# A change to a kernel

A Trainium2 kernel in raw Bass. Each change is traced through the code before it is run; then its result is given, and at the end why.

## The inputs

From the reference program:

~~~python
kernel_name = 'mk_xattn_seq_d1_seqx_r4_1aaac0'
~~~

The reference program's inputs, by name, type and shape:

~~~text
x: float32 [2, 512, 1024]
ctx_4096: float32 [2, 1024, 1024]
mask_BxS2_bf1: bool [2, 1024]
L0_xattn_Wq: float32 [1024, 1024]
L0_xattn_Wout: float32 [1024, 1024]
L0_xattn_ln_gamma: float32 [1024]
L0_xattn_ln_beta: float32 [1024]
~~~

## The kernel

This version passes the check below. Parts that the changes do not touch are left out, as marked.

~~~python
import numpy as np
import concourse.bass as bass
from concourse import mybir
F32 = mybir.dt.float32
F32R = mybir.dt.float32r
BF16 = mybir.dt.bfloat16
U8 = mybir.dt.uint8
ALU = mybir.AluOpType
ACT = mybir.ActivationFunctionType
BATCH, S, HID = 2, 512, 1024
T = 1024
HD = 32
P = 128
HPG = P // HD
GROUPS = HID // P
STEPS = GROUPS * BATCH
TOK = BATCH * S
TOK_TILES = TOK // P
KCH = HID // P
# ... lines 20 to 30 stand in the diff
FIRST_DIRECT = min(set(range(TT)) - set(POOL_TILES))
DVE_T = 32
STACKED = 6 * 16
M_ITEMS = HPG * ST
WOUT_BLOCKS = HID // P
SUMS_AT = (2, 5, 7)
LAST_SUMS_AT = (2, 3, 4)
PROJECTED = [0, 2, 1, 3] + list(range(4, STEPS))
def keys(a):
    return [("keys", a, 0)]
def maxima(a, *items):
    return [("max", a, i) for i in items]
def wout(o):
    return [("wout", 0, o)]
def bias(a):
    return [("bias", a, 0)]
FIRST_STEP = [
# ... lines 48 to 54 left out
    (maxima(2, 0), bias(1) + maxima(2, 1, 2, 3)),
]
STEP = [
# ... lines 58 to 63 left out
    ([], maxima(2, 0) + bias(1)),
    (maxima(2, 1), maxima(2, 2, 3)),
]
def is_first(n):
    return isinstance(n, int) and n == 0
def items_of(n):
    items = [([i for i in with_01 if n + i[1] < STEPS], [i for i in with_23 if n + i[1] < STEPS])
             for with_01, with_23 in (FIRST_STEP if n == 0 else STEP)]
    if n == STEPS - 2:
        items[TT - 1] = (wout(0), wout(1))
    if n == STEPS - 1:
        items = [([], []) for _ in range(TT)]
        for o, tt in zip(range(2, WOUT_BLOCKS), (1, 2, 3, 5, 6, 7)):
            items[tt] = ([], wout(o))
    return items
# ... lines 79 to 85 stand in the diff
              with_group(5, 12, 3), with_group(6, 15, 1), [("bias", 0), ("keys", 1)]]
# ... lines 87 to 93 stand in the diff
def vector_freed(n):
    return BEFORE_1 + PER_STEP * (n - 1)
VECTOR_FREED_LAST = vector_freed(STEPS - 2) + vector_items(items_of(STEPS - 2))
VECTOR_FREED_ALL = VECTOR_FREED_LAST + vector_items(items_of(STEPS - 1))
LAST_PARITY = (STEP_PARITY + len(flat(items_of(STEPS - 2)))) % 2
def build(nc, x, ctx, mask, wq, wout, gamma, beta, out):
    def sb(name, shape, dt):
        return nc.alloc_sbuf_tensor(name, shape, dt)
    ident = sb("ident", [P, P], F32)
    ones = sb("ones", [P, HD], F32)
    QA = sb("QA", [P, STEPS, S], F32)
    R = sb("R", [P, RING * HPG * (T + S)], F32R)
    KSZ, QSZ = HPG * T, HPG * S
    q_at = {2: RING * KSZ, 3: RING * KSZ + QSZ, 1: RING * KSZ + 2 * QSZ, 0: RING * KSZ + 3 * QSZ}
    KS = [R[:, r * KSZ:(r + 1) * KSZ].rearrange("p (h t) -> p h t", h=HPG) for r in range(RING)]
    QS = [R[:, q_at[r]:q_at[r] + QSZ].rearrange("p (h s) -> p h s", h=HPG) for r in range(RING)]
    XTh = [R[:, at:at + KCH * S].rearrange("p (k s) -> p k s", k=KCH) for at in (KSZ, 3 * KSZ)]
    XTl = [R[:, at:at + KCH * S].rearrange("p (k s) -> p k s", k=KCH) for at in (2 * KSZ, q_at[2])]
    KTh = sb("KTh", [P, T], F32R)
    KTl = sb("KTl", [P, T], F32R)
    WTh = [KTh[:, :], R[:, q_at[1]:q_at[1] + HID]]
    WTl = [KTl[:, :], R[:, q_at[1] + HID:q_at[1] + 2 * HID]]
    WOh = [R[:, at:at + GROUPS * S].rearrange("p (g n) -> p g n", n=S) for at in (0, 2 * KSZ)]
    WOl = [R[:, at:at + GROUPS * S].rearrange("p (g n) -> p g n", n=S) for at in (KSZ, q_at[1])]
    AH = [at.rearrange("p (g n) -> p g n", g=GROUPS) for at in (R[:, q_at[2]:q_at[2] + HID], KTh[:, :])]
    AL = [at.rearrange("p (g n) -> p g n", g=GROUPS) for at in (R[:, q_at[2] + HID:q_at[2] + 2 * HID], KTl[:, :])]
    C = [sb(f"C{r}", [P, TT, P], F32) for r in range(RING)]
    WR = [C[i][:, :, :].rearrange("p a c -> p (a c)") for i in range(2)]
    YT = [C[3][:, 4 * i:4 * i + 4, :].rearrange("p a c -> p (a c)") for i in range(2)]
    PR = sb("PR", [P, RING, HPG, S], F32)
    XS = PR[:, :, :, :].rearrange("p a b c -> p (a b c)").rearrange("p (t c) -> p t c", t=TOK_TILES)
    acc = sb("acc", [P, HPG, S], F32)
    WS = [acc[:, 2 * g:2 * g + 2, :].rearrange("p a b -> p (a b)") for g in range(2)]
    QTh = sb("QTh", [P, S], F32R)
    QTl = sb("QTl", [P, S], F32R)
# ... lines 129 to 143 stand in the diff
    veps = sb("veps", [P, TOK_TILES], F32)
    sd = sb("sd", [P, TOK_TILES], F32)
# ... lines 146 to 152 stand in the diff
    SM = nc.alloc_psum_tensor("SM", [P, S], F32)
# ... lines 154 to 162 stand in the diff
    xt_ready, y_ready, xt_split = sem("xt_ready"), sem("y_ready"), sem("xt_split")
    w_in = [sem(f"w_in{g}") for g in range(2)]
    wt_ready, wt_hi, wt_lo, q_done, q_copied = sem("wt_ready"), sem("wt_hi"), sem("wt_lo"), sem("q_done"), sem("q_copied")
# ... lines 166 to 173 stand in the diff
    gate = sem("gate")
    pv_done, pv_copied, sums_done, rsum_done, attn_done = (
        sem("pv_done"), sem("pv_copied"), sem("sums_done"), sem("rsum_done"), sem("attn_done"))
    wo_in = [sem(f"wo_in{g}") for g in range(2)]
    wo_ready, wo_hi = sem("wo_ready"), sem("wo_hi")
    xr_in = [sem(f"xr_in{q}") for q in range(2)]
    ah_done, al_done, o_ready, o_added = sem("ah_done"), sem("al_done"), sem("o_ready"), sem("o_added")
    out_in = [sem(f"out_in{q}") for q in range(2)]
    ctx_v = ctx.rearrange("b (t p) (g c) -> p b t g c", p=P, c=P)
    xt_v = x.rearrange("b (t p) c -> p (b t) c", p=P)
    out_v = out.rearrange("b (t p) c -> p (b t) c", p=P)
# ... lines 185 to 190 stand in the diff
        @block.sync
        def _(sp):
            def load_values(r, b, g):
                sp.dma_start(C[r][:, :, :], ctx_v[:, b, :, bass.ds(g, 1), :].rearrange("p t a c -> p t (a c)")).then_inc(c_in[r], 16)
            def load_wq(par, g):
                sp.dma_start(WS[par], wq_v[:, bass.ds(g, 1), :].rearrange("p a c -> p (a c)")).then_inc(w_in[par], 16)
            for t in range(ST):
# ... lines 198 to 200 left out
            for t in range(ST, TOK_TILES):
# ... lines 202 to 205 left out
            def key_rows(r, h):
                own = slice(h * HD, (h + 1) * HD)
                sp.dma_start(KS[r][0:HD, h, :].bitcast(F32), KTh[own, :].bitcast(F32)).then_inc(stack_in[h], 16)
                sp.dma_start(KS[r][HD:2 * HD, h, :].bitcast(F32), KTl[own, :].bitcast(F32)).then_inc(stack_in[h], 16)
                sp.dma_start(KS[r][2 * HD:3 * HD, h, :].bitcast(F32), KTh[own, :].bitcast(F32)).then_inc(stack_in[h], 16)
            def query_rows(r, h):
                own = slice(h * HD, (h + 1) * HD)
                sp.dma_start(QS[r][0:HD, h, :].bitcast(F32), QTh[own, :].bitcast(F32)).then_inc(stack_in[h], 16)
                sp.dma_start(QS[r][HD:2 * HD, h, :].bitcast(F32), QTh[own, :].bitcast(F32)).then_inc(stack_in[h], 16)
                sp.dma_start(QS[r][2 * HD:3 * HD, h, :].bitcast(F32), QTl[own, :].bitcast(F32)).then_inc(stack_in[h], 16)
# ... lines 216 to 221 left out
            def stack(n, u):
                queries_split(n)
                keys_split(n)
                for h in range(HPG):
                    key_rows(u % RING, h)
# ... lines 227 to 244 stand in the diff
            for h in range(HPG):
                query_rows(0, h)
            with sp.Fori(1, GROUPS // 2 - 1) as i:
                for g in range(2):
                    next_wq(g, 2 * i + g)
            bias_rows(0, 0)
            sp.wait_ge(q_done, BATCH * GROUPS - 1)
# ... lines 252 to 254 left out
            queries_split(1)
            sp.wait_ge(q_done, BATCH * GROUPS)
            for h in range(2):
                query_rows(1, h)
# ... lines 259 to 267 stand in the diff
            def step(n, u, g, values, stacks, bias):
                if values:
                    sp.wait_ge(pv_done, n)
                    load_values((u + 3) % RING, (u + 3) % BATCH, g)
                if stacks:
                    stack(n + 2, u + 2)
                if bias:
                    bias_rows(n + 1, u + 1)
            with sp.Fori(0, LOOPS) as j:
                for u in range(1, RING + 1):
                    step(RING * j + u, u, 2 * j + (u + 3) // BATCH, True, True, True)
            for n in APART:
                if n == STEPS - 2:
# ... lines 281 to 283 left out
                step(n, n % RING, (n + 3) // BATCH, n + 3 < STEPS, n + 2 < STEPS, n + 1 < STEPS)
# ... lines 285 to 288 left out
            sp.wait_ge(sums_done, STEPS)
# ... lines 290 to 300 left out
            for half in range(2):
                cs = slice(half * S, (half + 1) * S)
                sp.wait_ge(o_added, 2 * TOK_TILES - 1 + half)
# ... lines 304 to 307 left out
        def _(pool):
            pool.sem_inc(attn_done, 1)
            nc.gpsimd.memset(aux[:, :], 0.0).then_inc(const_done, 1)
            nc.gpsimd.memset(ident[:, :], 0.0).then_inc(const_done, 1)
            nc.gpsimd.memset(ones[:, :], 1.0).then_inc(const_done, 1)
# ... lines 313 to 320 stand in the diff
                pool.wait_ge(pv_copied, n + 1)
                pool.wait_ge(rsum_done, n + 1)
                pool.sem_inc(gate, 1)
                at = QA[:, bass.ds(n, 1), :].rearrange("p a s -> p (a s)")
                nc.gpsimd.tensor_tensor(at, at, rsum[:, :], ALU.mult).then_inc(attn_done, 1)
            def add_probs(n, k):
                first, tt = POOL_TILES[0], POOL_TILES[k + 1]
                if k == 0:
                    if not is_first(n):
# ... lines 330 to 332 left out
                pool.wait_ge(exp_done, 2 + TT * HPG * n + HPG * (tt + 1))
                a = PR[:, first % RING, :, :] if k == 0 else acc[:, :, :]
                nc.gpsimd.tensor_tensor(acc[:, :, :], a, PR[:, tt % RING, :, :], ALU.add).then_inc(pool_used, 1)
            def step(n, last=False):
                for k in range(ADDS):
                    add_probs(n, k)
                    if last and k == ADDS - 2:
                        normalise(n - 1)
                if not is_first(n) and not last:
                    normalise(n - 1)
            step(0)
            with pool.Fori(0, LOOPS) as j:
                for u in range(1, RING + 1):
                    step(RING * j + u)
            for n in APART:
                step(n, n == STEPS - 1)
            normalise(STEPS - 1)
        @block.scalar
        def _(act):
# ... lines 352 to 358 stand in the diff
                nc.scalar.activation(sd[:, ts], veps[:, ts], ACT.Sqrt).then_inc(sd_ready, 1)
            def normalised(t):
                act.wait_ge(norm_ready, t // ST + 1)
                nc.scalar.activation(XS[:, t, :], XS[:, t, :], ACT.Identity, scale=rstd[:, t:t + 1],
                                     bias=nmr[:, t:t + 1]).then_inc(xn_ready, 1)
            def scaled(i):
# ... lines 365 to 368 left out
                nc.scalar.activation(YT[i % 2], SX[i % 2][:, :], ACT.Identity, scale=cols[:, GAM + k:GAM + k + 1],
                                     bias=cols[:, BET + k:BET + k + 1]).then_inc(y_ready, 1)
            def key_high(n, par):
                act.wait_ge(kt_ready, n + 1)
                if not is_first(n):
                    for h in range(HPG):
                        act.wait_ge(stack_in[h], STACKED * n)
                nc.scalar.activation(KTh[:, :], MX[par][:, :], ACT.Copy).then_inc(kt_hi, 1)
            deviations(0)
            for t in range(ST):
                normalised(t)
            key_high(0, BUFFER["keys", 0])
            act.wait_ge(cols_ready, 1)
            scaled(0)
            deviations(1)
            for i in range(1, KCH):
                scaled(i)
                if i % 2:
                    normalised(ST + i // 2)
            def wt_high(g):
                act.wait_ge(wt_ready, g + 1)
                nc.scalar.activation(WTh[g % 2], MX[BUFFER["wq", g]][:, :], ACT.Copy).then_inc(wt_hi, 1)
# ... lines 391 to 404 stand in the diff
            scaled(KCH)
            scaled(KCH + 1)
            wt_high(1)
            for i in range(KCH + 2, 2 * KCH):
                scaled(i)
            for n, step_of in enumerate(PROJECTED[:2 * BATCH]):
                if n == 2 * BATCH - 1:
                    act.wait_ge(q_done, 2 * BATCH - 1)
                    wt_high(2)
                q_copy(n, step_of)
            for g in range(2, GROUPS):
                if g + 1 < GROUPS:
# ... lines 417 to 423 stand in the diff
                for b in range(BATCH):
                    q_copy(BATCH * g + b, BATCH * g + b)
            def exps(n, u, tt, pair):
                for h in (2 * pair, 2 * pair + 1):
                    q = TT * HPG * n + HPG * tt + h
                    if h == 0:
                        act.wait_ge(tile_used, TT * n + tt + 1)
                        old, m = (tt - RING, n) if tt >= RING else (tt + RING, n - 1)
# ... lines 432 to 440 stand in the diff
                nc.scalar.activation(QA[:, bass.ds(n, 1), :].rearrange("p a s -> p (a s)"), PV[:, :], ACT.Copy).then_inc(pv_copied, 1)
            def high_and_bias(n, items, at):
                for kind, a, i in items:
# ... lines 444 to 450 stand in the diff
                for tt in range(TT):
                    exps(n, u, tt, 0)
                    if tt == 0 and not first:
                        pv_copy(n - 1)
                    at = high_and_bias(n, items[tt][0], at)
                    exps(n, u, tt, 1)
                    at = high_and_bias(n, items[tt][1], at)
            step(0, 0, FIRST_STEP, FIRST_PARITY, first=True)
            with act.Fori(0, LOOPS) as j:
                for u in range(1, RING + 1):
                    step(RING * j + u, u, STEP, STEP_PARITY)
            for n in APART:
                step(n, n % RING, items_of(n), STEP_PARITY)
            pv_copy(STEPS - 1)
        @block.vector
        def _(dve):
            links = [0]
            def link(ins):
                links[0] += 1
                ins.then_inc(chain, 1)
                dve.wait_ge(chain, links[0])
            def statistics(b):
                ts = slice(b * ST, (b + 1) * ST)
                for t in range(b * ST, (b + 1) * ST):
                    dve.wait_ge(x_in[t], 16)
                    for half in range(2):
                        ins = nc.vector.bn_stats(stats[:, t, half, :], XS[:, t, half * S:(half + 1) * S])
                link(ins)
                for t in range(b * ST, (b + 1) * ST):
                    ins = nc.vector.bn_aggr(mv[:, t, :], stats[:, t, :, :].rearrange("p a b -> p (a b)"))
                link(ins)
                nc.vector.tensor_scalar(veps[:, ts], mv[:, ts, 1], EPS, None, ALU.add).then_inc(var_ready, 1)
            def norm_factors(b):
                ts = slice(b * ST, (b + 1) * ST)
                dve.wait_ge(sd_ready, b + 1)
                link(nc.vector.reciprocal(rstd[:, ts], sd[:, ts]))
                link(nc.vector.tensor_tensor(newt[:, ts], rstd[:, ts], rstd[:, ts], ALU.mult))
                link(nc.vector.tensor_tensor(newt[:, ts], newt[:, ts], veps[:, ts], ALU.mult))
                link(nc.vector.tensor_scalar(newt[:, ts], newt[:, ts], -0.5, 1.5, ALU.mult, ALU.add))
                link(nc.vector.tensor_tensor(rstd[:, ts], rstd[:, ts], newt[:, ts], ALU.mult))
                nc.vector.scalar_tensor_tensor(nmr[:, ts], mv[:, ts, 0], -1.0, rstd[:, ts], ALU.mult, ALU.mult).then_inc(norm_ready, 1)
            def split_x(i):
                b, k = divmod(i, KCH)
                dve.wait_ge(y_ready, i + 1)
                link(nc.vector.tensor_copy(XTh[b][:, k, :], YT[i % 2]))
                nc.vector.tensor_tensor(XTl[b][:, k, :], YT[i % 2], XTh[b][:, k, :].bitcast(F32), ALU.subtract).then_inc(xt_split, 1)
            def key_low(n, par):
                dve.wait_ge(kt_hi, n + 1)
                nc.vector.tensor_tensor(KTl[:, :], MX[par][:, :], KTh[:, :].bitcast(F32), ALU.subtract).then_inc(kt_lo, 1)
                dve.wait_ge(kt_lo, n + 1)
                dve.sem_inc(mx_freed, 1)
            def w_low(g):
                dve.wait_ge(wt_hi, g + 1)
# ... lines 504 to 513 stand in the diff
            key_low(0, BUFFER["keys", 0])
            norm_factors(1)
            for i in range(KCH):
                split_x(i)
            w_low(0)
            split_x(KCH)
            split_x(KCH + 1)
# ... lines 521 to 530 stand in the diff
                        dve.wait_ge(stack_in[h], STACKED * n)
                q = QA[:, bass.ds(n, 1), :].rearrange("p a s -> p (a s)")
                nc.vector.tensor_copy(QTh[:, :], q).then_inc(qt_hi, 1)
                dve.wait_ge(qt_hi, n + 1)
                nc.vector.tensor_tensor(QTl[:, :], q, QTh[:, :].bitcast(F32), ALU.subtract).then_inc(qt_lo, 1)
            def maximum(n, u, i, par):
# ... lines 537 to 557 stand in the diff
                    dve.wait_ge(attn_done, 1 + n)
                    nc.vector.transpose(rsum[:, :], SM[:, :]).then_inc(sums_turned, 1)
                if part == 1:
                    dve.wait_ge(sums_turned, n + 1)
                    nc.vector.reciprocal(rcol[:, :], rsum[:, :].rearrange("p (b i) -> p b i", i=DVE_T)[:, :, 0]).then_inc(recip_ready, 1)
                if part == 2:
                    dve.wait_ge(recip_ready, n + 1)
                    nc.vector.transpose(rsum[:, :].rearrange("p (b i) -> p b i", i=DVE_T),
                                        rcol[:, :].unsqueeze(2).to_broadcast([P, S // DVE_T, DVE_T])).then_inc(rsum_done, 1)
            dve.wait_ge(q_copied, 2 + 1)
            split_queries(0)
            for g in range(1, GROUPS):
                for item in WITH_GROUP[g]:
                    if item[0] == "wq":
                        w_low(item[1])
                    if item[0] == "max":
# ... lines 574 to 580 stand in the diff
                src = MX[par][:, :].rearrange("p (g n) -> p g n", n=P)
                dve.wait_ge(wo_ready, o + 1)
                nc.vector.tensor_copy(WOh[half][:, :, n:n + P], src).then_inc(wo_hi, 1)
# ... lines 584 to 590 stand in the diff
                    for kind, a, i in items[tt][0] + items[tt][1]:
                        if kind == "keys":
# ... lines 593 to 616 stand in the diff
                dve.wait_ge(ah_done, t + 1)
                nc.vector.tensor_tensor(AL[q][:, :, :], src, AH[q][:, :, :].bitcast(F32), ALU.subtract).then_inc(al_done, 1)
            def add_residual(t, i, q, stored=True):
                dve.wait_ge(xr_in[q], 16 * (i + 1))
                if stored:
                    dve.wait_ge(out_in[q], 16 * i)
                for half in range(2):
                    dve.wait_ge(o_ready, 2 * t + half + 1)
                    cs = slice(half * S, (half + 1) * S)
                    nc.vector.tensor_tensor(XS[:, 2 + q, cs], XS[:, q, cs], MX[q][:, cs], ALU.add).then_inc(o_added, 1)
            dve.wait_ge(attn_done, STEPS)
            split_attn(0, 0)
            split_attn(1, 1)
            for part in range(3):
                invert_sums(STEPS - 1, part)
# ... lines 632 to 634 left out
            dve.wait_ge(attn_done, 1 + STEPS)
# ... lines 636 to 642 left out
        def _(pe):
            pe.wait_ge(const_done, 5)
            def wt_transposes(g):
                pe.wait_ge(w_in[g % 2], 16 * (g // 2 + 1))
                for k in range(KCH):
                    ins = nc.tensor.transpose(MX[BUFFER["wq", g]][:, k * P:(k + 1) * P], WS[g % 2][:, k * P:(k + 1) * P], ident[:, :])
                ins.then_inc(wt_ready, 1)
            def keys_item(n, u, par, loads):
                pe.wait_ge(c_in[u % RING], 16 * loads)
# ... lines 652 to 658 stand in the diff
                b, k = divmod(i, KCH)
                pe.wait_ge(xn_ready, (b + 1) * ST)
                if i >= 2:
                    pe.wait_ge(y_ready, i - 1)
                for t in range(ST):
                    ins = nc.tensor.transpose(SX[i % 2][:, t * P:(t + 1) * P], XS[:, b * ST + t, k * P:(k + 1) * P], ident[:, :])
                ins.then_inc(xt_ready, 1)
            def project(g, b, chunks=range(KCH)):
                ops = [(WTh, XTh), (WTl, XTh), (WTh, XTl)]
                for k in chunks:
                    for o, (w, v) in enumerate(ops):
                        ins = nc.tensor.matmul(QP[b][:, :], w[g % 2][:, k * P:(k + 1) * P], v[b][:, k, :],
                                               start=(k == 0 and o == 0), stop=(k == KCH - 1 and o == 2))
                if KCH - 1 in chunks:
                    ins.then_inc(q_done, 1)
# ... lines 674 to 686 left out
            pe.wait_ge(xt_split, BATCH * KCH)
            project(0, 1)
            def max_item(n, u, i, par):
                h, st = divmod(i, ST)
                if st == 0:
                    pe.wait_ge(stack_in[h], STACKED * (n + 1))
                for half in range(2):
                    cs = slice(half * S, (half + 1) * S)
# ... lines 695 to 704 stand in the diff
                for k in range(KCH):
                    ins = nc.tensor.transpose(MX[par][:, k * P:(k + 1) * P], WR[o % 2][:, k * P:(k + 1) * P], ident[:, :])
                ins.then_inc(wo_ready, 1)
# ... lines 708 to 714 stand in the diff
            def sum_probs(tile, start, stop):
                for h in range(HPG):
                    ins = nc.tensor.matmul(SM[h * HD:(h + 1) * HD, :], ones[:, :], tile(h), start=start, stop=stop,
                                           skip_group_check=True)
                return ins
            def values(n, u, tt):
                pe.wait_ge(exp_done, 2 + TT * HPG * n + HPG * (tt + 1))
                if tt == 0 and not is_first(n):
                    pe.wait_ge(pv_copied, n)
                for h in range(HPG):
                    ins = nc.tensor.matmul(PV[h * HD:(h + 1) * HD, :], C[u % RING][:, tt, h * HD:(h + 1) * HD],
                                           PR[:, tt % RING, h, :], start=(tt == 0), stop=(tt == TT - 1), skip_group_check=True)
                if tt == TT - 1:
                    ins.then_inc(pv_done, 1)
                if tt in POOL_TILES:
                    ins.then_inc(tile_used, 1)
            def direct_sum(n, tt):
                if tt not in POOL_TILES:
                    if tt == FIRST_DIRECT:
                        if not is_first(n):
                            pe.wait_ge(sums_turned, n)
                        ins = sum_probs(lambda h: PR[:, tt % RING, h, :], True, False)
                    else:
                        ins = sum_probs(lambda h: PR[:, tt % RING, h, :], False, False)
                    ins.then_inc(tile_used, 1)
# ... lines 740 to 742 left out
            def before_step_0(at):
                kind, i = ORDER[at]
                old, o = ORDER[at - 2]
                if old == "wq":
# ... lines 747 to 753 stand in the diff
                elif kind == "max":
                    max_item(0, 0, i, at % 2)
# ... lines 756 to 763 stand in the diff
                before_step_0(at)
                if g == GROUPS - 1:
                    at += 1
                    before_step_0(at)
# ... lines 768 to 772 left out
                    before_step_0(i)
                pe.wait_ge(q_copied, 2 * g + 2 if g > 1 else 2 * g + 3)
                project(g, 1)
                for i in range(middle, end):
# ... lines 777 to 803 stand in the diff
                    if tt >= 1:
                        values(n, u, tt - 1)
                    elif not first:
                        values(n - 1, u + RING - 1, TT - 1)
                    for item in with_01:
                        mx_item(*item)
                    scores(n, u, tt, 2)
                    scores(n, u, tt, 3)
                    for item in with_23[:1]:
                        mx_item(*item)
                    if tt >= 1:
                        direct_sum(n, tt - 1)
                    elif not first:
                        direct_sum(n - 1, TT - 1)
                    if tt == SUM_SLOT and not first:
# ... lines 819 to 837 stand in the diff
                cs = slice(half * S, (half + 1) * S)
                ops = [(AH, WOh), (AL, WOh), (AH, WOl)]
                for g in range(GROUPS):
                    for o, (a, w) in enumerate(ops):
                        ins = nc.tensor.matmul(MX[q][:, cs], a[q][:, g, :], w[half][:, g, :],
                                               start=(g == 0 and o == 0), stop=(g == GROUPS - 1 and o == 2))
                ins.then_inc(o_ready, 1)
            pe.wait_ge(mx_freed, VECTOR_FREED_ALL - 1)
            pe.wait_ge(al_done, 1)
            project_out(0, 0)
            last_sum(STEPS - 1)
            pe.wait_ge(mx_freed, VECTOR_FREED_ALL)
# ... lines 850 to 859 left out
def kernel(**inputs):
# ... lines 861 to 866 left out
    for name in _INS:
# ... lines 868 to 871 left out
        args.append(nc.dram_tensor(f"in_{name}", a.shape, _mybir.dt.from_np(a.dtype), kind="ExternalInput").ap())
    out = nc.dram_tensor("out_0", (BATCH, S, HID), F32, kind="ExternalOutput").ap()
# ... lines 874 to 876 left out
~~~

## The check

Each version is built for the chip and then run in the instruction-level simulator with its race detector on. The run must end, and the outputs must be finite and agree with the reference within bounds. A version can fail by a data race, a semaphore race, a deadlock, NaN or inf, wrong values, a read of memory that it has not written, or a refusal by the build. The simulator fills memory that was never written with NaN and refuses most reads of bytes that still belong to an earlier tile.

## Change 1, to the kernel above

~~~diff
--- before.py
+++ after.py
@@ -20,11 +20,12 @@
 TT = T // P
 ST = S // P
 RING = 4
-BIAS = 3 * HD
+MASK = 3 * HD
+BIAS = MASK + 1
 ROWS = BIAS + 2
 SCALE = float(HD) ** -0.5
 EPS = 1e-5
-BIG = 3.0e38
+BIG = 1.75 * 2.0 ** 127
 POOL_TILES = (0, 1, 2, 4, 5, 6)
 ADDS = len(POOL_TILES) - 1
 SUM_SLOT = 1
@@ -79,7 +80,7 @@
 def flat(items):
     return [i for slot in items for part in slot for i in part]
 def vector_items(items):
-    return sum(i[0] != "bias" for i in flat(items))
+    return len(flat(items))
 def with_group(g, first, count):
     return [("wq", g + 1)] + [("max", i) for i in range(first, first + count)]
 WITH_GROUP = [with_group(0, 0, 0), with_group(1, 0, 2), with_group(2, 2, 4), with_group(3, 6, 3), with_group(4, 9, 3),
@@ -87,7 +88,7 @@
 ORDER = [("wq", 0), ("keys", 0)] + [i for items in WITH_GROUP for i in items]
 BUFFER = {item: at % 2 for at, item in enumerate(ORDER)}
 FIRST_PARITY = len(ORDER) % 2
-BEFORE = 2 + M_ITEMS
+BEFORE = 3 + M_ITEMS
 BEFORE_1 = BEFORE + vector_items(FIRST_STEP)
 PER_STEP = vector_items(STEP)
 STEP_PARITY = (FIRST_PARITY + len(flat(FIRST_STEP))) % 2
@@ -129,15 +130,14 @@
     rsum = sb("rsum", [P, S], F32)
     rcol = sb("rcol", [P, S // DVE_T], F32)
     warm = sb("warm", [P, 1], F32)
-    BT = sb("BT", [2 * HPG, S], F32R)
-    maskadd = sb("maskadd", [P, BATCH, T], BF16)
-    maskrow = rsum[:, :].bitcast(U8).rearrange("p (b t) -> p b t", b=BATCH)
-    mx = sb("mx", [P, 2, M_ITEMS], F32)
-    mxh = sb("mxh", [P, 2, M_ITEMS], F32R)
-    MM = sb("MM", [P, (ST - 1) * 2 * HPG + P], F32)
-    onesrow = QA[0:2, STEPS // 2:STEPS // 2 + 8, :]
+    BTh = sb("BTh", [HPG, S], F32R)
+    BTl = sb("BTl", [HPG, S], F32R)
+    mx = sb("mx", [P, 2, (ST - 1) * HPG + P], F32)
+    onesrow = QA[0:2, STEPS - 8:STEPS - 4, :]
+    maskadd = QA[0:BATCH, STEPS - 4:STEPS - 2, :].rearrange("p n s -> p (n s)")
+    maskrow = rsum[0:BATCH, 0:T // 4].bitcast(U8)
+    SPARE = 100
     aux = sb("aux", [P, P], F32)
-    auxm = sb("auxm", [P, P], U8)
     cols = sb("cols", [P, P], F32)
     stats = sb("stats", [P, TOK_TILES, 2, 6], F32)
     mv = sb("mv", [P, TOK_TILES, 2], F32)
@@ -146,7 +146,7 @@
     rstd = sb("rstd", [P, TOK_TILES], F32)
     newt = sb("newt", [P, TOK_TILES], F32)
     nmr = sb("nmr", [P, TOK_TILES], F32)
-    GAM, BET, MSK = 0, 32, 64
+    GAM, BET = 0, 32
     MX = [nc.alloc_psum_tensor(f"MX{i}", [P, T], F32) for i in range(2)]
     SX = [nc.alloc_psum_tensor(f"SX{i}", [P, S], F32) for i in range(2)]
     PV = nc.alloc_psum_tensor("PV", [P, S], F32)
@@ -154,9 +154,9 @@
     QP = [PV, SM]
     sem = nc.alloc_semaphore
     const_done = sem("const_done")
-    aux_in, aux_ready, aux_t, cols_ready = sem("aux_in"), sem("aux_ready"), sem("aux_t"), sem("cols_ready")
-    maskrow_in = sem("maskrow_in")
-    onesrow_ready, onesrow_in = sem("onesrow_ready"), sem("onesrow_in")
+    aux_in, aux_t, cols_ready = sem("aux_in"), sem("aux_t"), sem("cols_ready")
+    mask_in, mask_ready = sem("mask_in"), sem("mask_ready")
+    onesrow_ready, rows_in = sem("onesrow_ready"), [sem(f"rows_in{r}") for r in range(RING)]
     x_in = [sem(f"x_in{t}") for t in range(TOK_TILES)]
     chain = sem("chain")
     var_ready, sd_ready, norm_ready, xn_ready = sem("var_ready"), sem("sd_ready"), sem("norm_ready"), sem("xn_ready")
@@ -166,8 +166,8 @@
     c_in = [sem(f"c_in{r}") for r in range(RING)]
     kt_ready, kt_hi, kt_lo, qt_hi, qt_lo = sem("kt_ready"), sem("kt_hi"), sem("kt_lo"), sem("qt_hi"), sem("qt_lo")
     stack_in = [sem(f"stack_in{h}") for h in range(HPG)]
-    m_ready, mx_freed, mm_ready, bt_ready, bt_done = (
-        sem("m_ready"), sem("mx_freed"), sem("mm_ready"), sem("bt_ready"), sem("bt_done"))
+    m_ready, mx_freed, bt_ready, bt_hi, bt_lo = (
+        sem("m_ready"), sem("mx_freed"), sem("bt_ready"), sem("bt_hi"), sem("bt_lo"))
     bias_in = [sem(f"bias_in{h}") for h in range(HPG)]
     sums_turned, recip_ready = sem("sums_turned"), sem("recip_ready")
     scores_ready, exp_done, tile_used, pool_used = sem("scores_ready"), sem("exp_done"), sem("tile_used"), sem("pool_used")
@@ -185,6 +185,7 @@
     wq_v = wq.rearrange("(g p) c -> p g c", p=P)
     wo_v = wout.rearrange("(g p) c -> p g c", p=P)
     QAt = QA[:, :, :].rearrange("p (g b) s -> p g (b s)", b=BATCH)
+    FIRST_ROWS, LATER_ROWS = 16 * 5, 16 * 3
     LOOPS = STEPS // RING - 1
     APART = range(LOOPS * RING + 1, STEPS)
     with nc.Block() as block:
@@ -227,18 +228,33 @@
                     query_rows(u % RING, h)
             def bias_rows(n, u):
                 r = u % RING
-                sp.wait_ge(bt_done, n + 1)
+                sp.wait_ge(bt_lo, n + 1)
                 for h in range(HPG):
-                    sp.dma_start(QS[r][BIAS:ROWS, h, :].bitcast(F32), BT[2 * h:2 * h + 2, :].bitcast(F32)).then_inc(bias_in[h], 16)
+                    sp.dma_start(QS[r][BIAS:BIAS + 1, h, :].bitcast(F32), BTh[h:h + 1, :].bitcast(F32)).then_inc(bias_in[h], 16)
+                    sp.dma_start(QS[r][BIAS + 1:ROWS, h, :].bitcast(F32), BTl[h:h + 1, :].bitcast(F32)).then_inc(bias_in[h], 16)
+            def fixed_rows():
+                sp.wait_ge(onesrow_ready, 1)
+                sp.wait_ge(mask_ready, 1)
+                for b, row in enumerate((MASK, SPARE)):
+                    sp.dma_start(KS[0][row:row + 1, :, :].bitcast(F32),
+                                 maskadd[b:b + 1, :].unsqueeze(1).to_broadcast([1, HPG, T])).then_inc(rows_in[0], 16)
+                sp.dma_start(QS[0][MASK:BIAS, :, :].bitcast(F32), onesrow[0:1, :, :]).then_inc(rows_in[0], 16)
+                for half in range(2):
+                    hs = slice(2 * half, 2 * half + 2)
+                    sp.dma_start(KS[0][BIAS:ROWS, hs, :].rearrange("p h t -> p (h t)").bitcast(F32),
+                                 onesrow.rearrange("p n s -> p (n s)")).then_inc(rows_in[0], 16)
+            def later_rows(r):
+                row = (MASK, SPARE)[r % BATCH]
+                sp.dma_start(KS[r][MASK:BIAS, :, :].bitcast(F32), KS[0][row:row + 1, :, :].bitcast(F32)).then_inc(rows_in[r], 16)
+                sp.dma_start(KS[r][BIAS:ROWS, :, :].bitcast(F32), KS[0][BIAS:ROWS, :, :].bitcast(F32)).then_inc(rows_in[r], 16)
+                sp.dma_start(QS[r][MASK:BIAS, :, :].bitcast(F32), QS[0][MASK:BIAS, :, :].bitcast(F32)).then_inc(rows_in[r], 16)
             def next_wq(par, g):
                 sp.wait_ge(wt_ready, g + 1)
                 load_wq(par, g + 2)
             keys_split(0)
             for h in range(HPG):
                 key_rows(0, h)
-            sp.wait_ge(onesrow_ready, 1)
-            sp.dma_start(KS[0][BIAS:ROWS, :, :].rearrange("p h t -> p (h t)").bitcast(F32),
-                         onesrow.rearrange("p n s -> p (n s)")).then_inc(onesrow_in, 16)
+            fixed_rows()
             next_wq(0, 0)
             next_wq(1, 1)
             queries_split(0)
@@ -259,9 +275,9 @@
             for h in range(2, HPG):
                 key_rows(1, h)
                 query_rows(1, h)
-            sp.wait_ge(onesrow_in, 16)
+            sp.wait_ge(rows_in[0], FIRST_ROWS)
             for r in range(1, RING):
-                sp.dma_start(KS[r][BIAS:ROWS, :, :].bitcast(F32), KS[0][BIAS:ROWS, :, :].bitcast(F32)).then_inc(onesrow_in, 16)
+                later_rows(r)
             load_values(3, 1, 1)
             stack(2, 2)
             bias_rows(1, 1)
@@ -313,8 +329,7 @@
             pool.wait_ge(const_done, 3)
             nc.gpsimd.affine_select(out=ident[:, :], in_=ident[:, :], compare_op=ALU.not_equal, fill=1.0,
                                     base=0, pattern=[[-1, P]], channel_multiplier=1).then_inc(const_done, 1)
-            pool.dma_start(maskrow, mask.rearrange("b t -> (b t)").partition_broadcast(P).rearrange("p (b t) -> p b t", b=BATCH)).then_inc(maskrow_in, 16)
-            nc.gpsimd.memset(MM[:, :], 0.0).then_inc(const_done, 1)
+            nc.gpsimd.memset(mx[:, :, :], 0.0).then_inc(const_done, 1)
             nc.gpsimd.memset(onesrow, 1.0).then_inc(onesrow_ready, 1)
             pool.sem_inc(pool_used, ADDS)
             def normalise(n):
@@ -352,7 +367,7 @@
             act.wait_ge(const_done, 1)
             act.dma_start(aux[GAM:GAM + KCH, :], gamma.rearrange("(k p) -> k p", p=P)).then_inc(aux_in, 16)
             act.dma_start(aux[BET:BET + KCH, :], beta.rearrange("(k p) -> k p", p=P)).then_inc(aux_in, 16)
-            act.dma_start(auxm[MSK:MSK + BATCH * TT, :], mask.rearrange("b (t p) -> (b t) p", p=P)).then_inc(aux_in, 16)
+            act.dma_start(maskrow, mask).then_inc(mask_in, 16)
             def deviations(b):
                 act.wait_ge(var_ready, b + 1)
                 ts = slice(b * ST, (b + 1) * ST)
@@ -391,14 +406,14 @@
             def q_copy(n, step_of):
                 act.wait_ge(q_done, n + 1)
                 nc.scalar.activation(QA[:, step_of, :], QP[step_of % BATCH][:, :], ACT.Copy).then_inc(q_copied, 1)
-            def bias_copy(n, par):
+            def bias_high(n, par):
                 act.wait_ge(bt_ready, n + 1)
                 if not is_first(n):
                     for h in range(HPG):
-                        act.wait_ge(bias_in[h], 16 * n)
-                nc.scalar.activation(BT[:, :], MX[par][0:2 * HPG, 0:S], ACT.Copy).then_inc(bt_done, 1)
+                        act.wait_ge(bias_in[h], 32 * n)
+                nc.scalar.activation(BTh[:, :], MX[par][0:HPG, 0:S], ACT.Copy).then_inc(bt_hi, 1)
             act.sem_inc(q_copied, 2)
-            act.wait_ge(onesrow_in, 16)
+            act.wait_ge(rows_in[0], FIRST_ROWS)
             for h in range(HPG):
                 act.wait_ge(stack_in[h], STACKED // 2)
             wt_high(0)
@@ -417,7 +432,7 @@
                     act.wait_ge(q_done, BATCH * g)
                     wt_high(g + 1)
                 else:
-                    bias_copy(0, BUFFER["bias", 0])
+                    bias_high(0, BUFFER["bias", 0])
                     act.wait_ge(q_done, BATCH * g)
                     nc.scalar.activation(warm[:, :], cols[:, 0:1], ACT.Exp)
                     key_high(1, BUFFER["keys", 1])
@@ -432,9 +447,7 @@
                         if old in POOL_TILES:
                             act.wait_ge(pool_used, ADDS * m + ADDS + max(POOL_TILES.index(old), 1))
                     act.wait_ge(scores_ready, q + 1)
-                    b = u % BATCH
-                    nc.scalar.activation(PR[:, tt % RING, h, :], SX[h % 2][:, :], ACT.Exp, scale=SCALE,
-                                         bias=cols[:, MSK + b * TT + tt:MSK + b * TT + tt + 1]).then_inc(exp_done, 1)
+                    nc.scalar.activation(PR[:, tt % RING, h, :], SX[h % 2][:, :], ACT.Exp, scale=SCALE).then_inc(exp_done, 1)
             act.sem_inc(exp_done, 2)
             def pv_copy(n):
                 act.wait_ge(pv_done, n + 1)
@@ -444,7 +457,7 @@
                     if kind == "keys":
                         key_high(n + a, at % 2)
                     if kind == "bias":
-                        bias_copy(n + a, at % 2)
+                        bias_high(n + a, at % 2)
                     at += 1
                 return at
             def step(n, u, items, at, first=False):
@@ -504,10 +517,8 @@
                 nc.vector.tensor_tensor(WTl[g % 2], MX[BUFFER["wq", g]][:, :], WTh[g % 2].bitcast(F32), ALU.subtract).then_inc(wt_lo, 1)
             statistics(0)
             norm_factors(0)
-            dve.wait_ge(aux_in, 48)
-            dve.wait_ge(const_done, 5)
-            nc.vector.tensor_scalar(aux[MSK:MSK + BATCH * TT, :], auxm[MSK:MSK + BATCH * TT, :], BIG, -BIG,
-                                    ALU.mult, ALU.add).then_inc(aux_ready, 1)
+            dve.wait_ge(mask_in, 16)
+            nc.vector.tensor_scalar(maskadd, maskrow, BIG, -BIG, ALU.mult, ALU.add).then_inc(mask_ready, 1)
             dve.wait_ge(aux_t, 1)
             nc.vector.tensor_copy(cols[:, :], SM[:, 0:P]).then_inc(cols_ready, 1)
             statistics(1)
@@ -521,10 +532,6 @@
             w_low(1)
             for i in range(KCH + 2, 2 * KCH):
                 split_x(i)
-            dve.wait_ge(maskrow_in, 16)
-            for b in range(BATCH):
-                ins = nc.vector.tensor_scalar(maskadd[:, b, :], maskrow[:, b, :], BIG, -BIG, ALU.mult, ALU.add)
-            link(ins)
             def split_queries(n):
                 if not is_first(n):
                     for h in range(HPG):
@@ -537,21 +544,13 @@
                 h, st = divmod(i, ST)
                 c = st * HPG + h
                 dve.wait_ge(m_ready, M_ITEMS * n + i + 1)
-                dve.sem_inc(gate, 1)
-                nc.vector.tensor_tensor_reduce(out=MX[par][:, :], in0=MX[par][:, :], in1=maskadd[:, u % BATCH, :], scale=1.0,
-                                               scalar=-BIG, op0=ALU.add, op1=ALU.max,
-                                               accum_out=mx[:, u % 2, c:c + 1]).then_inc(mx_freed, 1)
-            def bias_columns(n, u, freed):
-                dve.wait_ge(mx_freed, freed)
-                if not is_first(n):
-                    dve.wait_ge(bt_ready, n)
-                nc.vector.tensor_scalar(mxh[:, u % 2, :], mx[:, u % 2, :], -1.0, None, ALU.mult).then_inc(mm_ready, 1)
-                dve.wait_ge(mm_ready, 3 * n + 1)
-                hi = mxh[:, u % 2, :].bitcast(F32)
-                cols_of = MM[:, 0:ST * 2 * HPG].rearrange("p (s h a) -> p s h a", h=HPG, a=2)
-                nc.vector.tensor_copy(cols_of[:, :, :, 0], hi.rearrange("p (s h) -> p s h", h=HPG)).then_inc(mm_ready, 1)
-                nc.vector.scalar_tensor_tensor(cols_of[:, :, :, 1], mx[:, u % 2, :].rearrange("p (s h) -> p s h", h=HPG), -1.0,
-                                               hi.rearrange("p (s h) -> p s h", h=HPG), ALU.mult, ALU.subtract).then_inc(mm_ready, 1)
+                nc.vector.tensor_reduce(mx[:, u % 2, c:c + 1], MX[par][:, :], mybir.AxisListType.X, ALU.max,
+                                        negate=True).then_inc(mx_freed, 1)
+            def bias_low(n, par):
+                dve.wait_ge(bt_hi, n + 1)
+                nc.vector.tensor_tensor(BTl[:, :], MX[par][0:HPG, 0:S], BTh[:, :].bitcast(F32), ALU.subtract).then_inc(bt_lo, 1)
+                dve.wait_ge(bt_lo, n + 1)
+                dve.sem_inc(mx_freed, 1)
             def invert_sums(n, part):
                 if part == 0:
                     dve.wait_ge(sums_done, n + 1)
@@ -574,7 +573,7 @@
                         maximum(0, 0, item[1], BUFFER[item])
                 if g == GROUPS - 4:
                     split_queries(1)
-            bias_columns(0, 0, BEFORE - 1)
+            bias_low(0, BUFFER["bias", 0])
             key_low(1, BUFFER["keys", 1])
             def wout_parts(o, par):
                 half, n = divmod(o * P, S)
@@ -584,7 +583,7 @@
                 dve.wait_ge(wo_hi, o + 1)
                 nc.vector.tensor_tensor(WOl[half][:, :, n:n + P], src, WOh[half][:, :, n:n + P].bitcast(F32),
                                         ALU.subtract).then_inc(mx_freed, 1)
-            def step(n, u, items, at, freed, sums_at=SUMS_AT, first=False):
+            def step(n, u, items, at, sums_at=SUMS_AT, first=False):
                 for tt in range(TT):
                     if tt in sums_at and not first:
                         invert_sums(n - 1, sums_at.index(tt))
@@ -593,24 +592,22 @@
                             if a == 2:
                                 split_queries(n + a)
                             key_low(n + a, at % 2)
-                            freed = freed + 1
+                        if kind == "bias":
+                            bias_low(n + a, at % 2)
                         if kind == "wout":
                             wout_parts(i, at % 2)
                         if kind == "max":
                             maximum(n + a, u + a, i, at % 2)
-                            freed = freed + 1
-                            if i == M_ITEMS - 1:
-                                bias_columns(n + a, u + a, freed)
                         at += 1
-            step(0, 0, FIRST_STEP, FIRST_PARITY, BEFORE, first=True)
+            step(0, 0, FIRST_STEP, FIRST_PARITY, first=True)
             with dve.Fori(0, LOOPS) as j:
                 for u in range(1, RING + 1):
                     n = RING * j + u
-                    step(n, u, STEP, STEP_PARITY, vector_freed(n))
+                    step(n, u, STEP, STEP_PARITY)
             for n in APART[:-1]:
-                step(n, n % RING, items_of(n), STEP_PARITY, vector_freed(n))
+                step(n, n % RING, items_of(n), STEP_PARITY)
             n = STEPS - 1
-            step(n, n % RING, items_of(n), LAST_PARITY, VECTOR_FREED_LAST, LAST_SUMS_AT)
+            step(n, n % RING, items_of(n), LAST_PARITY, LAST_SUMS_AT)
             def split_attn(t, q):
                 src = QAt[:, :, bass.ds(t * P, P)]
                 nc.vector.tensor_copy(AH[q][:, :, :], src).then_inc(ah_done, 1)
@@ -652,7 +649,7 @@
                 for t in range(TT):
                     ins = nc.tensor.transpose(MX[par][:, t * P:(t + 1) * P], C[u % RING][:, t, :], ident[:, :])
                 ins.then_inc(kt_ready, 1)
-            pe.wait_ge(aux_ready, 1)
+            pe.wait_ge(aux_in, 32)
             nc.tensor.transpose(SM[:, 0:P], aux[:, :], ident[:, :]).then_inc(aux_t, 1)
             keys_item(0, 0, BUFFER["keys", 0], 1)
             def transpose_x(i):
@@ -695,10 +692,9 @@
                     ins = nc.tensor.matmul(MX[par][:, cs], QS[u % RING][0:BIAS, h, st * P:(st + 1) * P],
                                            KS[u % RING][0:BIAS, h, cs], start=True, stop=True)
                 ins.then_inc(m_ready, 1)
-            def bias_item(n, par):
-                pe.wait_ge(mm_ready, 3 * (n + 1))
+            def bias_item(n, u, par):
                 for st in range(ST):
-                    ins = nc.tensor.transpose(MX[par][:, st * P:(st + 1) * P], MM[:, st * 2 * HPG:st * 2 * HPG + P], ident[:, :])
+                    ins = nc.tensor.transpose(MX[par][:, st * P:(st + 1) * P], mx[:, u % 2, st * HPG:st * HPG + P], ident[:, :])
                 ins.then_inc(bt_ready, 1)
             def wout_item(o, par):
                 pe.wait_ge(wo_in[o % 2], 16 * (o // 2 + 1))
@@ -708,7 +704,7 @@
             def scores(n, u, tt, h):
                 q = TT * HPG * n + HPG * tt + h
                 if tt == 0:
-                    pe.wait_ge(bias_in[h], 16 * (n + 1))
+                    pe.wait_ge(bias_in[h], 32 * (n + 1))
                 pe.wait_ge(exp_done, q + 1)
                 nc.tensor.matmul(SX[h % 2][:, :], KS[u % RING][0:ROWS, h, tt * P:(tt + 1) * P], QS[u % RING][0:ROWS, h, :],
                                  start=True, stop=True).then_inc(scores_ready, 1)
@@ -747,7 +743,7 @@
                     pe.wait_ge(wt_lo, o + 1)
                 elif old == "keys":
                     pe.wait_ge(mx_freed, 1)
-                else:
+                elif old == "max":
                     pe.wait_ge(mx_freed, 1 + o + 1)
                 if kind == "wq":
                     wt_transposes(i)
@@ -756,8 +752,10 @@
                 elif kind == "keys":
                     keys_item(i, i, at % 2, 1)
                 else:
-                    bias_item(0, at % 2)
+                    pe.wait_ge(mx_freed, 1 + M_ITEMS)
+                    bias_item(0, 0, at % 2)
             at = 2 + len(WITH_GROUP[0])
+            pe.wait_ge(rows_in[0], FIRST_ROWS)
             for g in range(1, GROUPS):
                 end = at + len(WITH_GROUP[g])
                 pe.wait_ge(wt_lo, g + 1)
@@ -777,27 +775,25 @@
                     before_step_0(i)
                 at = end
             pe.sem_inc(tile_used, RING)
-            pe.wait_ge(onesrow_in, 16)
-            def step(n, u, items, before, at, loads, freed, first=False):
-                kinds = list(before)
+            def step(n, u, items, at, loads, freed, first=False):
+                last_kind = None
                 for tt in range(TT):
                     def mx_item(kind, a, i):
-                        nonlocal at, freed
-                        if kinds[-2] == "bias":
-                            pe.wait_ge(bt_done, n + 1 + (len(kinds) >= 4))
-                        else:
-                            pe.wait_ge(mx_freed, freed - (kinds[-1] != "bias"))
+                        nonlocal at, freed, last_kind
+                        pe.wait_ge(mx_freed, freed - (kind != "bias" or last_kind != ("max", M_ITEMS - 1)))
                         if kind == "keys":
                             keys_item(n + a, u + a, at % 2, loads)
                         elif kind == "bias":
-                            bias_item(n + a, at % 2)
+                            bias_item(n + a, u + a, at % 2)
                         elif kind == "wout":
                             wout_item(i, at % 2)
                         else:
+                            if first and i == 0:
+                                pe.wait_ge(rows_in[a], LATER_ROWS)
                             max_item(n + a, u + a, i, at % 2)
                         at += 1
-                        freed = freed + (kind != "bias")
-                        kinds.append(kind)
+                        freed = freed + 1
+                        last_kind = (kind, i)
                     scores(n, u, tt, 0)
                     scores(n, u, tt, 1)
                     with_01, with_23 = items[tt]
@@ -819,19 +815,16 @@
                         last_sum(n - 1)
                     for item in with_23[1:]:
                         mx_item(*item)
-            last_kinds = [item[0] for item in ORDER[-2:]]
-            step(0, 0, FIRST_STEP, last_kinds, FIRST_PARITY, 1, BEFORE, first=True)
-            pe.wait_ge(onesrow_in, 16 * RING)
-            last_kinds = [item[0] for item in flat(STEP)[-2:]]
+            step(0, 0, FIRST_STEP, FIRST_PARITY, 1, BEFORE, first=True)
+            pe.wait_ge(rows_in[RING - 1], LATER_ROWS)
             with pe.Fori(0, LOOPS) as j:
                 for u in range(1, RING + 1):
                     n = RING * j + u
-                    step(n, u, STEP, last_kinds, STEP_PARITY, j + 1 + (u + 2) // RING, vector_freed(n))
+                    step(n, u, STEP, STEP_PARITY, j + 1 + (u + 2) // RING, vector_freed(n))
             for n in APART[:-1]:
-                step(n, n % RING, items_of(n), last_kinds, STEP_PARITY, (n + 2) // RING + 1, vector_freed(n))
+                step(n, n % RING, items_of(n), STEP_PARITY, (n + 2) // RING + 1, vector_freed(n))
             n = STEPS - 1
-            last_kinds = [item[0] for item in flat(items_of(n - 1))[-2:]]
-            step(n, n % RING, items_of(n), last_kinds, LAST_PARITY, None, VECTOR_FREED_LAST)
+            step(n, n % RING, items_of(n), LAST_PARITY, None, VECTOR_FREED_LAST)
             values(n, n % RING, TT - 1)
             direct_sum(n, TT - 1)
             def project_out(q, half):
~~~

### Trace

1. Hunks in order.
- Constants: MASK=96, BIAS=97, ROWS=99, BIG=1.75·2^127.
- `vector_items` now counts bias items; BEFORE=3+16=19.
- Buffers: BT becomes BTh and BTl [4,512]; mx grows to [P,2,140]; mxh, MM, auxm go; onesrow and maskadd move into QA; maskrow is two partitions of rsum; SPARE=100.
- Semaphores: mask_in, mask_ready, rows_in[4], bt_hi and bt_lo replace maskrow_in, aux_ready, onesrow_in, mm_ready and bt_done.
- SP: two bias DMAs per head, `fixed_rows`, `later_rows`.
- Pool: memset of mx; its mask DMA goes.
- ACT: mask DMA, `bias_high`, exp without a bias column.
- DVE: maskadd once, `tensor_reduce(... negate=True)`, `bias_low`.
- PE: aux_in 32, `bias_item` from mx, new rows_in and mx_freed waits.

2. Shapes. maskrow is `rsum[0:BATCH, 0:T // 4]`, 256 fp32 = 1024 bytes, so [2,1024] U8 matches mask. maskadd is two QA steps, 2·512=1024. onesrow is QA steps 8..11, 2048 elements: it fills two heads of KS[0] (2·1024) per half, and one QS[0] row of 4·512. mx slices reach 12+128=140, exactly its width. All fit.

3. Are mask bytes valid before use? ACT issues the mask DMA into rsum with mask_in; DVE has `dve.wait_ge(mask_in, 16)` and writes maskadd with mask_ready. rsum is next written by DVE in `invert_sums`, which is reached only after sums_done; PE's sums descend from exps, scores and the fixed rows, themselves after mask_ready. The read is complete by then.

4. Do QA projections overwrite onesrow or maskadd too early? The first q_copy into step 8 is far past `act.wait_ge(rows_in[0], FIRST_ROWS)`. fixed_rows issues 2 mask DMAs, 1 query ones DMA and 2 key ones DMAs: 5·16=80=FIRST_ROWS. All five reads have finished when the wait passes; SP itself waited onesrow_ready and mask_ready, ordering the Pool and DVE writes.

5. Rows of R. KS[0] is R columns 0..4095 and QS[0] lies at q_at[0]; no XT or WT alias covers them before attention, so writing rows 96 to 100 there early harms nothing. KS[1..3] and QS[1..3] alias XT and WT. `later_rows` is issued after `sp.wait_ge(q_done, BATCH * GROUPS)`, when every projection has finished. Its sources are covered by `sp.wait_ge(rows_in[0], FIRST_ROWS)`, and it issues three DMAs per r, 48=LATER_ROWS. Batch is r%2: KS[1] and KS[3] take the SPARE row, which holds b=1, as step parity requires. Later stacks write rows 0..95 only, so the mask rows stay.

6. Does PE read a row before it lands? Group 1 starts after `pe.wait_ge(rows_in[0], FIRST_ROWS)`, covering maxima of step 0 and its scores. In step 0, `if first and i == 0` waits rows_in[1] before max(1,0) and rows_in[2] before max(2,0). rows_in[3] is waited before the Fori, where max(3,0) appears first. SP reaches later_rows without needing PE's step 0, so there is no cycle.

7. Removed waits. DVE lost const_done 5. It first writes mx in `maximum`, after m_ready; PE issued that matmul after `pe.wait_ge(const_done, 5)`. The five increments are aux, ident, ones, affine_select and mx, so the zeroing precedes the write. PE reads aux after the two gamma/beta DMAs, 32; the aux memset precedes both.

8. mx_freed counts. Before step 0: keys0 gives 1, sixteen maxima give 17, bias0 18, keys1 19=BEFORE. bias0's buffer was last wq 7, guarded by wt_lo; its operand by `1 + M_ITEMS`=17. keys1's buffer was max 15: 17 again. DVE order is maxima, `bias_low`, `key_low`, the same as PE's.

9. Steps. PE waits freed−1 normally, meaning everything except the latest item has been released, so the two-deep MX buffer is clear. For a bias directly after max 15 it waits freed. In FIRST_STEP and STEP, max(2,0) stands between: freed−1 still covers max(1,15). At n=14 the a=2 items are filtered out, last_kind is ("max",15), and the full wait applies. vector_freed and VECTOR_FREED_ALL now count biases as well, consistent with `dve.sem_inc(mx_freed, 1)` in bias_low.

10. Could the DVE's new wait on bt_hi deadlock? In STEP slot 6, PE issues bias(1) after scores 2 and 3; ACT does exps of pair 1, then bias_high. Slot 7's max(2,1) needs only items before the bias; max(2,2) needs bias freed, which needs ACT work whose scores are already issued. In FIRST_STEP slot 7, max(2,2) comes after scores(7,3), so ACT can pass exps and reach bias_high. The exps' Pool adds for step n need normalise of n−2 at most, whose rsum_done comes from DVE's step n−1. Lines 330 to 332 are omitted, but the change does not alter them. No loop closes in the printed lines.

11. Overwrites. BTh is rewritten after bias_in reaches 32·n on each head: two DMAs of 16. BTl is rewritten after bt_hi, hence after the same wait. The next pair on bias_in needs bt_lo, so increments of different steps do not mix. mx parity: maxima of n+3 follow bias_low(n+1) on DVE, which waited for bt_hi and so bt_ready; PE's read is over. Maxima of n+2 use the other half.

12. Operands. bias_low has one PSUM input and one SBUF input; the Trainium skill's PSUM page allows VectorE at most one PSUM tensor input, and it is met. ACT then DVE read the MX bank in bt_hi order; that page's collision rule for a bank is respected. DMA partition 97 or 100 starts carry no compute operand; the matmuls start at partition 0.

13. Values. mask 0 gives −BIG, mask 1 gives 0. 1.75 has a short mantissa, so F32R rounding leaves it exact, and |BIG|≈2.98e38 is below the fp32 maximum; adding a score or a negated maximum rounds back. An all-masked row gives mx=+BIG and a sum near 0. exp of −BIG·SCALE is 0. The transpose puts column st·4+h on partition h, columns st·128, so BTh row h is −max over s; hi plus lo keeps its precision. Reading negate as negating the result agrees with that use; the printed lines do not define it.

14. Space: maskadd (4 KiB per partition) and MM go, mx grows by about 1 KiB; the total falls.

15. Nothing found fails. The riskiest new access is PE's transpose of mx, closed by `pe.wait_ge(mx_freed, freed - (kind != "bias" or last_kind != ("max", M_ITEMS - 1)))`; next are mask rows in aliased R, closed by q_done 16 and rows_in. The forecast is a pass, with some doubt over builder handling of the reduce and broadcast DMA.

Verdict before the run: it passes the check (chance of passing: 82 in 100).

### Result

The version passed the check. It also gave the right result on a Trainium2 chip.

## Why change 1 passed

A near version failed with a data race:

~~~text
RaceCondition: Single-core race (core 0)
READ(mx) without proper synchronization with prior op WRITE(mx) which is DVE instruction #440, but this READ is only synchronized with DVE instructions through #439.
Prior Instruction I-2901 : DVE TensorReduce wait:S[m_ready]>=256 out=[dt.float32@mx_set+155:[[280, 128], [1, 1]]] in=[dt.float32@MX0_set:[[1024, 128], [1, 1024]]] op=AluOpType.max axis=AxisListType.X negate=True  update:S[mx_freed]++1
[cut]
~~~

From that version to this one:

~~~diff
--- before.py
+++ after.py
@@ -777,8 +777,9 @@
             pe.sem_inc(tile_used, RING)
             def step(n, u, items, at, loads, freed, first=False):
+                last_kind = None
                 for tt in range(TT):
                     def mx_item(kind, a, i):
-                        nonlocal at, freed
-                        pe.wait_ge(mx_freed, freed - 1)
+                        nonlocal at, freed, last_kind
+                        pe.wait_ge(mx_freed, freed - (kind != "bias" or last_kind != ("max", M_ITEMS - 1)))
                         if kind == "keys":
                             keys_item(n + a, u + a, at % 2, loads)
@@ -793,4 +794,5 @@
                         at += 1
                         freed = freed + 1
+                        last_kind = (kind, i)
                     scores(n, u, tt, 0)
                     scores(n, u, tt, 1)
~~~

The new danger is that PE now transposes `mx` itself. `bias_item` has no wait of its own, so `mx_item` must wait until DVE has written the last maximum.

In STEP the tail `maxima(2, 0) + bias(1)` puts one item between max 15 of the next step and its bias, so `freed - 1` already covers max 15. At n = STEPS-2 = 14, `items_of` drops the a=2 items. The bias of step 15 then directly follows max 15, and `freed - 1` omits exactly that reduce.

The message shows this: `m_ready>=256` is 16·15+15+1, that is n=15, i=15. The offset `mx_set+155` is 140+15, column 3·4+3 of half 1. The reader is synchronized through DVE #439, one short of #440. The part of the message shown names no reader, but the only read of `mx` in the printed code is the transpose in `bias_item`.

The passing line `freed - (kind != "bias" or last_kind != ("max", M_ITEMS - 1))` waits for the full `freed` in that case alone, with `last_kind = (kind, i)` recording the neighbour. The rule comes from the code and the message: an `mx_freed` wait does not order a read after a write later than those it counts.

The trace in hindsight. The forecast was right. One detail of step 1 is false: `onesrow` does not move into QA. It already lay there, as `QA[0:2, STEPS // 2:STEPS // 2 + 8, :]`, and only shrinks from eight steps to four; no later step rests on this. Step 9 decided it: it singled out n=14, where the a=2 items vanish and `last_kind` is max 15, which is exactly the place of the near version's race. Step 15 named that same wait as the riskiest access.

Steps 6 and 9 rest partly on left-out FIRST_STEP and STEP entries, and step 10 on the Pool wait lines it names as omitted. Step 13 read `negate=True` from its use. The pass settles the doubts about the builder accepting the reduce and the broadcast DMA.

To carry over. When a PE read of an SBUF buffer is covered only by a shared counter wait of "all but the latest item", check the tail steps where filtered items make the producer the immediate predecessor of the reader.
